# A change to a kernel

A Trainium2 kernel in raw Bass. Each change is traced through the code before it is run; then its result is given, and at the end why.

## The inputs

From the reference program:

~~~python
kernel_name = 'mk_sandwich_d4_jaxref_r8_a27c64'
~~~

The reference program's inputs, by name, type and shape:

~~~text
L0_attn_x: float32 [4, 512, 128]
L0_attn_w_qkv: float32 [384, 128]
L0_attn_w_proj: float32 [128, 128]
L0_attn_b_proj: float32 [128]
L0_attn_rel_bias_table: float32 [32, 16]
L0_ffn_wqkv: float32 [2, 128, 1536]
L0_ffn_q_scale: float32 [2, 64]
L0_ffn_k_scale: float32 [2, 64]
L0_ffn_wo: float32 [2, 512, 128]
L0_ffn_ln_g: float32 [2, 128]
L0_ffn_ln_b: float32 [2, 128]
L0_ffn_w1: float32 [2, 128, 682]
L0_ffn_b1: float32 [2, 682]
L0_ffn_w2: float32 [2, 341, 128]
L0_ffn_b2: float32 [2, 128]
L1_attn_gamma: float32 [128]
L1_attn_beta: float32 [128]
L1_attn_Wqkv: float32 [128, 384]
L1_attn_Wout: float32 [128, 128]
L1_ffn_gate_w: float32 [8, 128]
L1_ffn_gate_b: float32 [8]
L1_ffn_w1: float32 [8, 128, 512]
L1_ffn_b1: float32 [8, 512]
L1_ffn_w3: float32 [8, 128, 512]
L1_ffn_b3: float32 [8, 512]
L1_ffn_w2: float32 [8, 256, 128]
L1_ffn_b2: float32 [8, 128]
L1_ffn_sw1: float32 [128, 512]
L1_ffn_sb1: float32 [512]
L1_ffn_sw3: float32 [128, 512]
L1_ffn_sb3: float32 [512]
L1_ffn_sw2: float32 [256, 128]
L1_ffn_sb2: float32 [128]
L2_attn_w_qkv: float32 [384, 128]
L2_attn_w_proj: float32 [128, 128]
L2_attn_b_proj: float32 [128]
L2_attn_rpe_q_table: float32 [16, 8, 63]
L2_attn_rpe_k_table: float32 [16, 8, 63]
L2_attn_rpe_v_table: float32 [16, 63, 8]
L2_ffn_W1: float32 [8, 512, 128]
L2_ffn_W2: float32 [8, 128, 512]
L2_ffn_Wr: float32 [8, 128]
L3_attn_Wq: float32 [128, 128]
L3_attn_bq: float32 [128]
L3_attn_Wk: float32 [128, 128]
L3_attn_bk: float32 [128]
L3_attn_Wv: float32 [128, 128]
L3_attn_bv: float32 [128]
L3_attn_Wo: float32 [128, 128]
L3_attn_bo: float32 [128]
L3_attn_Wtq: float32 [2, 128]
L3_attn_btq: float32 [2]
L3_attn_Wfq: float32 [128, 2]
L3_attn_bfq: float32 [128]
L3_ffn_W_exp: float32 [128, 512]
L3_ffn_b_exp: float32 [512]
L3_ffn_up_weights: float32 [9, 256, 2, 2]
L3_ffn_up_bias: float32 [512]
L3_ffn_down_weights: float32 [9, 256, 2, 2]
L3_ffn_W_con: float32 [512, 128]
L3_ffn_b_con: float32 [128]
L3_ffn_down_bias: float32 [128]
~~~

## The kernel

This version passes the check below. Parts that the changes do not touch are left out, as marked.

~~~python
from contextlib import ExitStack
import numpy as np
import concourse.bass as bass
from concourse import mybir
F32 = mybir.dt.float32
ALU = mybir.AluOpType
ACT = mybir.ActivationFunctionType
AX = mybir.AxisListType.X
P = 128
D = 128
B = 4
N = 512
NT = N // P
T = B * NT
RING = 2 * NT
LN_EPS = 1e-5
# ... lines 17 to 43 left out
class Chain:
# ... lines 45 to 49 left out
    def wait(self):
        self.eng.wait_ge(self.sem, self.n)
    def link(self, ins):
        self.mark(ins)
        self.wait()
class LayerNorm:
    def __init__(self, s, half, tiles=NT, name="ln"):
# ... lines 57 to 64 left out
    def statistics(self, v, chain, src, n=NT, eps=LN_EPS):
        for t in range(n):
            chain.mark(v.bn_stats(self.stats[:, t, :], src(t)))
        chain.wait()
        for t in range(n):
            chain.mark(v.bn_aggr(self.mv[:, t, :], self.stats[:, t, :]))
        chain.wait()
        v.tensor_scalar(self.veps[:, 0:n], self.mv[:, 0:n, 1], eps, None, ALU.add).then_inc(self.var_ready, 1)
        self.n += 1
    def normalize(self, v, chain, src, dst, n=NT):
        v.wait_ge(self.rstd_ready, self.n)
        for t in range(n):
            chain.mark(v.tensor_scalar(dst(t), src(t), self.mv[:, t, 0:1], self.rstd[:, t:t + 1],
                                       ALU.subtract, ALU.mult))
# ... lines 79 to 83 left out
class RowNorm:
# ... lines 85 to 92 left out
    def statistics(self, v, chain, k, src):
        i = k % 2
        for t in range(NT):
            chain.mark(v.bn_stats(self.stats[:, i, t, :], src(t)))
        chain.wait()
        for t in range(NT):
            chain.mark(v.bn_aggr(self.mv[:, i, t, :], self.stats[:, i, t, :]))
        chain.wait()
        if k >= 2:
            v.wait_ge(self.rstd_ready, k - 1)
        v.tensor_scalar(self.veps[:, i, :], self.mv[:, i, :, 1], LN_EPS, None, ALU.add).then_inc(self.var_ready, 1)
    def normalize(self, v, chain, k, src, dst):
        i = k % 2
        v.wait_ge(self.rstd_ready, k + 1)
        for t in range(NT):
            chain.mark(v.tensor_scalar(dst(t), src(t), self.mv[:, i, t, 0:1], self.rstd[:, i, t:t + 1], ALU.subtract, ALU.mult))
# ... lines 109 to 112 left out
    def pipeline(self, v, chain, src, dst, ready, free=None):
        for b in range(B + 1):
            if b < B:
                self.statistics(v, chain, b, lambda t: src(b, t))
            if b:
                if free is not None and b >= 3:
                    v.wait_ge(free, b - 2)
                self.normalize(v, chain, b - 1, lambda t: src(b - 1, t), lambda t: dst(b - 1, t))
                chain.wait()
# ... lines 122 to 166 left out
def l0_attn(nc, xs, c, w, scratch):
# ... lines 168 to 170 left out
    with ExitStack() as ctx:
        s = Stage(nc, ctx, "l0a")
        ln = RowNorm(s, c["half"])
# ... lines 174 to 211 left out
        with nc.Block() as block:
# ... lines 213 to 263 left out
            def _(v):
# ... lines 265 to 300 left out
                def normalize(g, b, h):
                    r, o = rd[:, b % 2, :].unsqueeze(2), ps_q[b % 2].rearrange("p (t w) -> p t w", w=VW)
                    v.wait_ge(m["ot_ps"], g + 1)
                    v.reciprocal(r, o[:, :, HD:HD + 1]).then_inc(m["pool"], 1)
                    v.wait_ge(m["pool"], g + 1)
                    v.tensor_tensor(ao[:, b * NT:(b + 1) * NT, bass.ds(h * HD, HD)], o[:, :, 0:HD],
                                    r.broadcast_to([P, NT, HD]), ALU.mult).then_inc(m["o_done"], 1)
# ... lines 308 to 311 left out
                def late(j, i, first):
# ... lines 313 to 316 left out
                    if e == NT - 1 and not (first and g < 0):
                        normalize(i * (2 * B) + g, g % B, i * 2 + g // B)
# ... lines 319 to 334 left out
                for b in range(B + 1):
                    if b < B:
                        v.wait_ge(m["y_ps"], b + 1)
                        ch.link(v.tensor_tensor(y[:, b % 2, :, :], (ps_x, ps_s[0])[b % 2][:, :].rearrange("p (t d) -> p t d", d=D),
                                                bproj[:, :].unsqueeze(1).broadcast_to([P, NT, D]), ALU.add))
                        v.sem_inc(m["y_ready"], 1)
                        ln.statistics(v, ch, B + b, lambda t: y[:, b % 2, t, :])
                    if b:
                        ln.normalize(v, ch, B + b - 1, lambda t: y[:, (b - 1) % 2, t, :], lambda t: zb[:, (b - 1) % 2, t, :])
                        ch.wait()
                        xb = xs[:, (b - 1) * NT:b * NT, :]
                        ch.mark(v.tensor_tensor(xb, xb, zb[:, (b - 1) % 2, :, :], ALU.add))
                ch.wait()
# ... lines 348 to 389 left out
            def _(pe):
# ... lines 391 to 427 left out
                def transposes(n, j, half):
                    pe.wait_ge(m["p_ready"], n + 1)
                    if half is not None:
# ... lines 431 to 450 left out
                    e = j - L0_TR_LAG
                    if not (first and e < 0) and e < 2 * UNITS:
                        transposes(i * (2 * UNITS) + e, e % (2 * UNITS), None if first and e < 4 else i * UNITS + e // 2 - 1)
                    g, e = divmod(j - L0_PV_LAG, NT)
                    if e == NT - 1 and not (first and g < 0) and g < 2 * B:
                        if g % B == 0:
                            pe.wait_ge(m["vh_ready"], i * 2 + g // B + 1)
                        values(i * (2 * B) + g, g % B, g // B % 2)
                    g, e = divmod(j - L0_OT_LAG, NT)
                    if e == NT - 1 and not (first and g < 0):
                        by_query(i * (2 * B) + g, g % B)
                def turn(i, first):
                    for j in range(2 * UNITS):
                        if j % UNITS == 0:
                            pe.wait_ge(turn_loaded[j // UNITS], i * (16 * LOADS) + 16 * LOADS)
                        scores(i * (2 * UNITS) + j, j, j // UNITS)
                        late(j, i, first)
                turn(0, True)
                with pe.Fori(1, HEADS // 2) as i:
                    turn(i, False)
                for j in range(2 * UNITS, 2 * UNITS + L0_OT_LAG):
                    late(j, HEADS // 2 - 1, False)
                pe.wait_ge(m["o_done"], HEADS * B)
                for b in range(B + 1):
                    if b < B:
                        if b >= 2:
                            pe.wait_ge(m["aoT_ready"], b - 1)
                        for t in range(NT):
                            last = pe.transpose((ps_t, ps_s[1])[b % 2][:, tile(t)], ao[:, b * NT + t, :], ident[:, :])
                        last.then_inc(m["at_ps"], 1)
                    if b:
                        pe.wait_ge(m["aoT_ready"], b)
                        if b >= 3:
                            pe.wait_ge(m["y_ready"], b - 2)
                        for t in range(NT):
                            last = pe.matmul((ps_x, ps_s[0])[(b - 1) % 2][:, tile(t)], aoT[:, (b - 1) % 2, tile(t)], wT[:, 3, :], start=True, stop=True)
                        last.then_inc(m["y_ps"], 1)
def l0_scratch(nc):
    return {"qk3": nc.dram_tensor("l0_qk3", (2, 3, P, T * P), BF16).ap(),
            "tbd": nc.dram_tensor("l0_bias", (HEADS, REL), F32).ap()}
F_HEADS, F_HD, F_WIN = 8, 64, 64
F_DEPTH = 2
F_HID = 341
F_INNER = F_HEADS * F_HD
F_PAIRS = F_HEADS // 2
F_CHUNKS = [(j, min(P, F_HID - j)) for j in range(0, F_HID, P)]
F_WINDOWS = N // F_WIN
F_GROUP = 4
F_STEPS = NT * F_HEADS // F_GROUP
F_VW = F_HD + 1
QK_SCALE = 8.0
def rotary_tables():
    half = np.arange(0, F_HD, 2, dtype=np.float32)
    inv = (np.float32(1.0) / np.power(np.float32(10000.0), half / np.float32(F_HD))).astype(np.float32)
    t = np.arange(N, dtype=np.float32)
    fr = np.concatenate([t[:, None] * inv[None, :]] * 2, axis=1).astype(np.float64)
    base = ((half + np.float32(0.4 * F_HD)) / np.float32(1.4 * F_HD)).astype(np.float64)
    scale = base[None, :] ** ((t - N // 2) / (F_WIN // 2))[:, None].astype(np.float64)
    scale = np.concatenate([scale, scale], axis=1)
    sign = np.where(np.arange(F_HD) < F_HD // 2, -1.0, 1.0)[None, :]
    tabs = [np.cos(fr) * scale * QK_SCALE, sign * np.sin(fr) * scale * QK_SCALE, np.cos(fr) / scale, sign * np.sin(fr) / scale]
    return np.stack(tabs).astype(np.float32)
def window_mask():
    i, c = np.arange(P)[:, None] % F_WIN, np.arange(P)[None, :]
    inner = (c >= i) & (c <= i + F_WIN)
    first = inner & ((np.arange(P)[:, None] >= F_WIN) | (c >= F_WIN))
    return np.stack([np.where(m, 0.0, NEG) for m in (inner, first)], axis=1).astype(np.float32)
F_SIDE = [
    (-8, 0, "shift", 0), (-8, 0, "q", 0), (-8, 1, "k", 0), (-7, 1, "v", 0),
    (-6, 0, "q", 1), (-6, 1, "k", 1), (-5, 0, "qT", 0), (-5, 0, "kT", 0), (-5, 1, "v", 1),
    (-4, 0, "q", 2), (-4, 1, "k", 2), (-3, 0, "qT", 1), (-3, 0, "kT", 1), (-3, 1, "v", 2),
    (-2, 0, "q", 3), (-2, 1, "k", 3), (-1, 0, "qT", 2), (-1, 0, "kT", 2), (-1, 1, "v", 3),
    (1, 0, "qT", 3), (1, 0, "kT", 3),
    (4, 0, "oT", 0), (6, 0, "oT", 1), (8, 0, "oT", 2), (10, 0, "oT", 3),
    (12, 0, "rT", 0), (13, 0, "h", 0), (15, 0, "hnT", 0),
# ... lines 526 to 532 stand in the diff
    STEPS = LB * F_STEPS
    side, agenda, count = {}, {}, [0, 0]
    for step in range(F_FIRST, STEPS - F_STEPS + F_LAST + 1):
        for part in range(2):
            for offset, at, what, t in F_SIDE:
                lb, off = divmod(step - offset, F_STEPS)
                if off == 0 and at == part and 0 <= lb < LB:
                    bank = sum(count) % 2
                    side[lb, what, t] = (bank, count[bank])
                    count[bank] += 1
                    agenda.setdefault((step, part), []).append((lb, what, t))
    with ExitStack() as ctx:
        s = Stage(nc, ctx, "l0f")
        ln = LayerNorm(s, c["half"])
        first = RowNorm(s, c["half"], "first")
        r = s.sb("r", [P, T, D])
        wqkv = s.sb("wqkv", [P, F_DEPTH, 3 * F_INNER])
        wo = s.sb("wo", [P, F_DEPTH, F_PAIRS, D])
        w1 = s.sb("w1", [P, F_DEPTH, 2 * F_HID])
        w2 = s.sb("w2", [P, F_DEPTH, len(F_CHUNKS), D])
        b1 = s.sb("b1", [P, F_DEPTH, 2, len(F_CHUNKS)])
        b2 = s.sb("b2", [P, F_DEPTH, D])
        gb = s.sb("gamma_beta", [P, F_DEPTH, 2])
        qks = s.sb("qk_scale", [P, F_DEPTH, 2, F_HD])
        cs = s.sb("cos_scaled", [P, F_DEPTH, 2, NT, F_HD])
        sn = s.sb("sin_scaled", [P, F_DEPTH, 2, NT, F_HD])
        maskf = s.sb("mask_f32", [P, 2, P])
        mask = s.sb("mask", [P, 2, P], BF16)
        identb = s.sb("identb", [P, P], BF16)
        hT = s.sb("hT", [P, N])
        h1T = s.sb("h1T", [P, N])
        raw = s.sb("raw", [P, 2, 16, F_HD])
        sq = s.sb("sq", [P, 16, F_HD])
        ss = s.sb("ss", [P, 2, 16])
        rn = s.sb("rn", [P, 2, 16])
        ct = s.sb("ct", [P, 2, 16, F_HD])
        st = s.sb("st", [P, 2, 16, F_HD])
        qk = s.sb("qk", [P, 2, 16, F_HD])
        qT = s.sb("qT", [P, 2, F_PAIRS, N])
        kT = s.sb("kT", [P, 2, F_PAIRS, F_WIN + N])
        vw = s.sb("vw", [P, 2, F_WINDOWS, F_HEADS, F_VW])
        mx = s.sb("mx", [P, 2, 2, 2])
        sd = s.sb("sd", [P, 2, 2, 2, P])
        pT = s.sb("pT", [P, 2, F_GROUP, P])
        rr = s.sb("rr", [P, 2, F_GROUP])
        on = s.sb("on", [P, 2, 2, F_GROUP, F_HD])
        oT = s.sb("oT", [P, 2, F_PAIRS, P])
        ht = s.sb("ht", [P, NT, D])
        hn = s.sb("hn", [P, NT, D])
        hnT = s.sb("hnT", [P, N])
        ge = s.sb("ge", [P, len(F_CHUNKS), N])
        hid = s.sb("hid", [P, len(F_CHUNKS), N])
        rot = sq
        ps_side = [s.ps(f"ps_side{i}", [P, N]) for i in range(2)]
        ps_s = s.ps("ps_s", [P, 2, 512])
        ps_p = s.ps("ps_p", [P, 512])
        ps_o = s.ps("ps_o", [P, 2, 512])
        ps_w = s.ps("ps_w", [P, N])
        names = ("tab_loaded qkv_loaded loaded consts_ready r_ready side_ps0 side_ps1 side_read0 side_read1 sq_ready ss_ready rn_ready ct_ready st_ready "
                 "sum_ready qk_ready s_ps mx_ready sd_ready t_ps p_ready o_ps rr_ready on_ready wo_ps v_shifted "
                 "r1_ready hn_ready zeroed dve")
        m = {n: s.sem(n) for n in names.split()}
        side_ps, side_read = [m["side_ps0"], m["side_ps1"]], [m["side_read0"], m["side_read1"]]
        ident = c["ident"]
        tile = lambda t: slice(t * P, (t + 1) * P)
        H = F_HD // 2
        ROT = 2 * 2 * NT * F_HD
        def written(eng, lb, what, t=0):
            bank, n = side[lb, what, t]
            eng.wait_ge(side_ps[bank], n + 1)
            return ps_side[bank]
        def read(ins, lb, what, t=0):
            ins.then_inc(side_read[side[lb, what, t][0]], 1)
        def taken(eng, lb, what, t=0):
            bank, n = side[lb, what, t]
            eng.wait_ge(side_read[bank], n + 1)
# ... lines 609 to 613 left out
        def due(step, offset):
            lb, off = divmod(step - offset, F_STEPS)
            return lb if off == 0 and 0 <= lb < LB else None
        def group(step):
            lb, g = divmod(step, F_STEPS)
            return lb, g // 2, g % 2, step % 2
        with nc.Block() as block:
            REST = 1 + F_DEPTH * (4 + 3 * len(F_CHUNKS))
            @block.sync
            def _(sp):
                def ld(dst, src, sem=m["loaded"]):
                    sp.dma_start(dst, src).then_inc(sem, 16)
                ld(rot[:, :, :].rearrange("p a d -> p (a d)")[:, 0:ROT].rearrange("p (k t d) -> p k t d", k=4, d=F_HD),
                   w["rotary"].rearrange("k (t p) d -> p k t d", p=P), m["tab_loaded"])
                for l in range(F_DEPTH):
                    ld(qks[:, l, 0, :], w["q_scale"][l].partition_broadcast(P), m["tab_loaded"])
                    ld(qks[:, l, 1, :], w["k_scale"][l].partition_broadcast(P), m["tab_loaded"])
                for l in range(F_DEPTH):
                    ld(wqkv[:, l, :], w["wqkv"][l], m["qkv_loaded"])
                ld(maskf[:, :, :], w["window_mask"], m["tab_loaded"])
                ld(w1[:, :, :], w["w1"].rearrange("l p n -> p l n"))
                for l in range(F_DEPTH):
                    ld(wo[:, l, :, :], w["wo"][l].rearrange("(a p) d -> p a d", p=P))
                    ld(b2[:, l, :], w["b2"][l].partition_broadcast(P))
                    ld(gb[:, l, 0:1], w["ln_g"][l].rearrange("(p a) -> p a", a=1))
                    ld(gb[:, l, 1:2], w["ln_b"][l].rearrange("(p a) -> p a", a=1))
                    for j, (o, k) in enumerate(F_CHUNKS):
                        ld(w2[0:k, l, j, :], w["w2"][l][o:o + k, :])
                        for i in range(2):
                            ld(b1[0:k, l, i, j:j + 1], w["b1"][l][i * F_HID + o:i * F_HID + o + k].rearrange("(p a) -> p a", a=1))
                for lb in range(LB):
                    u = lb % 2
                    for t in range(NT):
                        taken(sp, lb, "v", t)
                    if lb == 0:
                        sp.wait_ge(m["zeroed"], 2)
                    sp.dma_start(vw[F_WIN:P, u, 0::2, :, :], vw[0:F_WIN, u, 1::2, :, :]).then_inc(m["v_shifted"], 16)
                    sp.dma_start(vw[0:F_WIN, u, 2::2, :, :], vw[F_WIN:P, u, 1:F_WINDOWS - 1:2, :, :]).then_inc(m["v_shifted"], 16)
            @block.gpsimd
            def _(g):
                g.memset(vw[0:F_WIN, :, 0, :, :], 0.0).then_inc(m["zeroed"], 1)
                g.memset(vw[:, :, 1::2, :, F_HD:F_VW], 1.0).then_inc(m["zeroed"], 1)
                first.powers(g, B)
                norms = 0
                g.wait_ge(m["consts_ready"], 1)
                for step in steps():
                    for offset, t in F_ROTATE.items():
                        lb = due(step, offset)
                        if lb is None:
                            continue
                        l, n, u = lb // B, lb * NT + t, t % 2
                        taken(g, lb, "q", t)
                        taken(g, lb, "k", t)
                        if n >= 2:
                            g.wait_ge(m["sum_ready"], n - 1)
                        by_kind = lambda x: x.rearrange("p (i h) d -> p i h d", i=2)
                        g.tensor_tensor(by_kind(ct[:, u, :, :]), by_kind(raw[:, u, :, :]),
                                        cs[:, l, :, t, :].unsqueeze(2).broadcast_to([P, 2, 8, F_HD]), ALU.mult).then_inc(m["ct_ready"], 1)
                        if n >= 2:
                            g.wait_ge(m["qk_ready"], n - 1)
                        for e in range(2):
                            last = g.tensor_tensor(by_kind(st[:, u, :, e * H:(e + 1) * H]), by_kind(raw[:, u, :, (1 - e) * H:(2 - e) * H]),
                                                   sn[:, l, :, t, e * H:(e + 1) * H].unsqueeze(2).broadcast_to([P, 2, 8, H]), ALU.mult)
                        last.then_inc(m["st_ready"], 1)
                    for offset, t in F_ROTATE.items():
                        lb = due(step, offset + 1)
                        if lb is None:
                            continue
                        n, u = lb * NT + t, t % 2
                        g.wait_ge(m["ss_ready"], n + 1)
# ... lines 684 to 690 stand in the diff
                    lb = due(step, F_FINAL)
                    if lb is not None and lb >= LB - B:
                        ln.powers(g, norms + 1, start=norms)
                        norms += 1
            @block.vector
            def _(v):
                ch = Chain(v, m["dve"])
                ch.mark(v.memset(hT[D // 2:P, 0:1], 0.0))
                ch.mark(v.memset(h1T[D // 2:P, 0:1], 0.0))
                ch.mark(v.memset(kT[:, :, :, 0:F_WIN], 0.0))
                first.pipeline(v, ch, lambda b, t: xs[:, b * NT + t, :], lambda b, t: r[:, b * NT + t, :], m["r_ready"])
                v.wait_ge(m["tab_loaded"], 16 * (2 + 2 * F_DEPTH))
                ch.mark(v.tensor_copy(mask[:, :, :], maskf[:, :, :]))
                ch.mark(v.tensor_copy(identb[:, :], ident[:, :]))
                tabs = rot[:, :, :].rearrange("p a d -> p (a d)")[:, 0:ROT].rearrange("p (i k t d) -> p i k t d", i=2, k=2, d=F_HD)
                for l in range(F_DEPTH):
                    for i in range(2):
                        ch.mark(v.tensor_tensor(cs[:, l, i, :, :], tabs[:, i, 0, :, :],
                                                qks[:, l, i, :].unsqueeze(1).broadcast_to([P, NT, F_HD]), ALU.mult))
                        for e in range(2):
                            ch.mark(v.tensor_tensor(sn[:, l, i, :, e * H:(e + 1) * H], tabs[:, i, 1, :, e * H:(e + 1) * H],
                                                    qks[:, l, i, (1 - e) * H:(2 - e) * H].unsqueeze(1).broadcast_to([P, NT, H]), ALU.mult))
                ch.wait()
                v.sem_inc(m["consts_ready"], 1)
                scored = ps_s[:, :, 0:2 * P].rearrange("p e (a k) -> p e a k", a=2)
                for step in steps():
                    u = step % 2
                    if step == 0:
                        v.wait_ge(m["loaded"], 16 * REST)
                    if live(step):
                        v.wait_ge(m["s_ps"], step + 1)
                        v.tensor_reduce(mx[:, u, :, :], scored, AX, ALU.max).then_inc(m["mx_ready"], 1)
                    for offset, t in F_ROTATE.items():
                        lb = due(step, offset + 2)
                        if lb is not None:
                            n, k = lb * NT + t, t % 2
                            v.wait_ge(m["rn_ready"], n + 1)
                            v.wait_ge(m["sum_ready"], n + 1)
                            if t >= 2:
                                taken(v, lb, "qT", t - 2)
                                taken(v, lb, "kT", t - 2)
                            elif lb:
                                taken(v, lb - 1, "qT", t + 2)
                                taken(v, lb - 1, "kT", t + 2)
                            v.tensor_tensor(qk[:, k, :, :], st[:, k, :, :], rn[:, k, :].unsqueeze(2).broadcast_to([P, 16, F_HD]),
                                            ALU.mult).then_inc(m["qk_ready"], 1)
                    if live(step):
                        v.wait_ge(m["mx_ready"], step + 1)
                        if step >= 2:
                            v.wait_ge(m["t_ps"], step - 1)
                        v.tensor_tensor(sd[:, u, :, :, :], scored, mx[:, u, :, :].unsqueeze(3).broadcast_to([P, 2, 2, P]),
                                        ALU.subtract).then_inc(m["sd_ready"], 1)
                    lb = due(step, F_OUT)
                    if lb is not None:
                        l, b = lb // B, lb % B
                        rb = r[:, b * NT:(b + 1) * NT, :]
                        ch.link(v.tensor_tensor(rb, rb, b2[:, l, :].unsqueeze(1).broadcast_to([P, NT, D]), ALU.add))
                        bank = written(v, lb, "y")
                        read(v.tensor_tensor(rb, rb, bank[:, :].rearrange("p (t d) -> p t d", d=D), ALU.add), lb, "y")
                        taken(v, lb, "y")
                        v.sem_inc(m["r_ready"], 1)
                    lb = due(step, F_SUM)
                    if lb is not None:
                        b = lb % B
                        rb = r[:, b * NT:(b + 1) * NT, :]
                        v.wait_ge(m["wo_ps"], (lb + 1) * NT)
                        v.tensor_tensor(rb, rb, ps_w[:, :].rearrange("p (t d) -> p t d", d=D), ALU.add).then_inc(m["r1_ready"], 1)
                    for offset, t in F_ROTATE.items():
                        lb = due(step, offset + 1)
                        if lb is not None:
                            n, k = lb * NT + t, t % 2
                            v.wait_ge(m["sq_ready"], n + 1)
                            ch.link(v.tensor_reduce(ss[:, k, :], sq[:, :, :], AX, ALU.add))
                            v.tensor_scalar(ss[:, k, :], ss[:, k, :], 1e-24, None, ALU.max).then_inc(m["ss_ready"], 1)
                    if live(step - 2):
                        n = step - 2
                        lb, t, hq, k = group(n)
                        o = ps_o[:, k, 0:F_GROUP * F_VW].rearrange("p (h d) -> p h d", d=F_VW)
                        v.wait_ge(m["o_ps"], n + 1)
                        v.reciprocal(rr[:, k, :].unsqueeze(2), o[:, :, F_HD:F_VW]).then_inc(m["rr_ready"], 1)
                        v.wait_ge(m["rr_ready"], n + 1)
                        if n // 2 >= 2:
                            taken(v, (n // 2 - 2) // NT, "oT", (n // 2 - 2) % NT)
                        v.tensor_tensor(on[:, n // 2 % 2, hq, :, :], o[:, :, 0:F_HD],
                                        rr[:, k, :].unsqueeze(2).broadcast_to([P, F_GROUP, F_HD]), ALU.mult).then_inc(m["on_ready"], 1)
                    for offset, t in F_ROTATE.items():
                        lb = due(step, offset + 1)
                        if lb is not None:
                            n, k = lb * NT + t, t % 2
# ... lines 780 to 790 stand in the diff
                    for lb, what, t in agenda.get((step, 0), []) + agenda.get((step, 1), []):
                        if what == "a":
                            l, (o, k) = lb // B, F_CHUNKS[t]
                            bank = written(v, lb, "a", t)
                            taken(v, lb, "g", t)
                            read(v.scalar_tensor_tensor(out=hid[0:k, t, :], in0=bank[0:k, :], scalar=b1[0:k, l, 0, t:t + 1],
                                                        in1=ge[0:k, t, :], op0=ALU.add, op1=ALU.mult), lb, "a", t)
                    lb = due(step, F_FINAL)
                    if lb is not None and lb >= LB - B:
                        b = lb % B
                        x = lambda t: r[:, b * NT + t, :]
                        ln.statistics(v, ch, x)
                        ln.normalize(v, ch, x, lambda t: hn[:, t, :])
                        ch.wait()
                        xb = xs[:, b * NT:(b + 1) * NT, :]
                        ch.link(v.tensor_tensor(xb, xb, hn[:, :, :], ALU.add))
            @block.scalar
            def _(a):
                def shifted(dst, bank):
                    a.copy(dst[0:D // 2, :], bank[0:D // 2, :])
                    return a.copy(dst[D // 2:P, 1:N], bank[D // 2:P, 0:N - 1])
                def side_reads(step, part):
                    for lb, what, t in agenda.get((step, part), []):
                        l, n, u = lb // B, lb * NT + t, t % 2
                        if what == "shift":
                            read(shifted(hT, written(a, lb, what)), lb, what)
                        if what in ("q", "k"):
                            i = "qk".index(what)
                            bank = written(a, lb, what, t)
                            if i == 0 and n >= 2:
                                a.wait_ge(m["ct_ready"], n - 1)
                                a.wait_ge(m["st_ready"], n - 1)
                            read(a.copy(raw[:, u, 8 * i:8 * i + 8, :], bank[:, :].rearrange("p (h d) -> p h d", d=F_HD)), lb, what, t)
                            if i == 1:
                                taken(a, lb, "q", t)
                                taken(a, lb, "k", t)
                                if n >= 1:
                                    a.wait_ge(m["ss_ready"], n)
                                else:
                                    a.wait_ge(m["consts_ready"], 1)
                                a.activation(sq[:, :, :], raw[:, u, :, :], ACT.Square).then_inc(m["sq_ready"], 1)
                        if what == "v":
                            bank = written(a, lb, what, t)
                            if lb >= 2:
                                a.wait_ge(m["o_ps"], (lb - 1) * F_STEPS)
                            read(a.copy(vw[:, lb % 2, 2 * t + 1, :, 0:F_HD], bank[:, :].rearrange("p (h d) -> p h d", d=F_HD)), lb, what, t)
                        if what == "qT":
                            bank = written(a, lb, what, t)
                            read(a.copy(qT[:, lb % 2, :, tile(t)], bank[:, :].rearrange("p (a n) -> p a n", n=P)), lb, what, t)
                        if what == "kT":
                            bank = written(a, lb, what, t)
                            read(a.copy(kT[:, lb % 2, :, F_WIN + t * P:F_WIN + (t + 1) * P],
                                        bank[:, :].rearrange("p (a n) -> p a n", n=P)), lb, what, t)
                        if what == "oT":
                            bank = written(a, lb, what, t)
                            if n >= 2:
                                a.wait_ge(m["wo_ps"], n - 1)
                            read(a.copy(oT[:, u, :, :], bank[:, :].rearrange("p (a n) -> p a n", n=P)), lb, what, t)
                        if what == "rT":
                            read(shifted(h1T, written(a, lb, what)), lb, what)
                        if what == "h":
                            bank = written(a, lb, what)
                            read(a.copy(ht[:, :, :], bank[:, :].rearrange("p (t d) -> p t d", d=D)), lb, what)
                        if what == "hnT":
                            bank = written(a, lb, what)
                            read(a.activation(hnT[:, :], bank[:, :], ACT.Identity, bias=gb[:, l, 1:2], scale=gb[:, l, 0:1]), lb, what)
                        if what == "g":
                            k = F_CHUNKS[t][1]
                            bank = written(a, lb, what, t)
                            read(a.activation(ge[0:k, t, :], bank[0:k, :], ACT.Gelu, bias=b1[0:k, l, 1, t:t + 1]), lb, what, t)
                def exponentials(n):
                    u = n % 2
                    a.wait_ge(m["t_ps"], n + 1)
                    if n >= 2:
                        a.wait_ge(m["o_ps"], n - 1)
                    a.activation(pT[:, u, :, :], ps_p[:, :].rearrange("p (h n) -> p h n", n=P), ACT.Exp).then_inc(m["p_ready"], 1)
                for step in steps():
                    if step == 0:
                        a.wait_ge(m["loaded"], 16 * REST)
                    side_reads(step, 0)
                    if live(step - 1):
                        exponentials(step - 1)
                    side_reads(step, 1)
            @block.tensor
            def _(pe):
                def side_work(step, part):
                    for lb, what, t in agenda.get((step, part), []):
                        l, b = lb // B, lb % B
                        num, n = side[lb, what, t]
# ... lines 880 to 882 left out
                        if what in ("shift", "rT"):
# ... lines 884 to 889 left out
                        if what in ("q", "k", "v"):
                            i = "qkv".index(what)
                            taken(pe, lb, "shift")
# ... lines 893 to 907 left out
                        if what == "h":
                            taken(pe, lb, "rT")
                            for i in range(NT):
                                last = pe.transpose(bank[:, tile(i)], h1T[:, tile(i)], ident[:, :])
                        if what == "hnT":
                            pe.wait_ge(m["hn_ready"], lb + 1)
                            for i in range(NT):
                                last = pe.transpose(bank[:, tile(i)], hn[:, i, :], ident[:, :])
                        if what in ("a", "g"):
                            taken(pe, lb, "hnT")
                            o, k = F_CHUNKS[t]
                            o += F_HID * (what == "g")
                            last = pe.matmul(bank[0:k, :], w1[:, l, o:o + k], hnT[:, :], start=True, stop=True)
                        if what == "y":
                            for q in range(len(F_CHUNKS)):
                                taken(pe, lb, "a", q)
# ... lines 924 to 928 left out
                def scores(n):
                    lb, t, hq, u = group(n)
                    if hq == 0:
                        taken(pe, lb, "qT", t)
                        taken(pe, lb, "kT", t)
# ... lines 934 to 968 left out
                def project(n):
                    lb, t = n // NT, n % NT
                    taken(pe, lb, "oT", t)
# ... lines 972 to 992 left out
def l1_attn(nc, xs, c, w):
    with ExitStack() as ctx:
# ... lines 995 to 1013 left out
        ln = LayerNorm(s, c["half"])
# ... lines 1015 to 1027 left out
        with nc.Block() as block:
# ... lines 1029 to 1045 left out
            def _(v):
                ch = Chain(v, dve)
                ch.link(v.memset(va[:, :, :, D:D + 1], 1.0))
                def row_sums(b):
                    norm_x.statistics(v, ch, b, lambda t: xs[:, b * NT + t, :])
                def rows(b):
                    norm_x.normalize(v, ch, b, lambda t: xs[:, b * NT + t, :], lambda t: z[:, b * NT + t, :])
                    ch.wait()
                    norm_z.statistics(v, ch, b, lambda t: z[:, b * NT + t, :])
                def inputs(b):
                    norm_z.normalize(v, ch, b, lambda t: z[:, b * NT + t, :], lambda t: zn[:, b * NT + t, :])
                    ch.wait()
# ... lines 1058 to 1077 left out
                def attention(b):
                    for i in range(2):
                        v.wait_ge(o_ready, 2 * b + i + 1)
                        o, r = ps_o[i], rden[:, 2 * i:2 * i + 2, :]
                        ch.link(v.tensor_scalar(r, o[:, :, D:D + L1_HEADS], DENOM_EPS, None, ALU.add))
                        ch.link(v.reciprocal(r, r))
# ... lines 1084 to 1089 left out
                def residual(b):
                    v.wait_ge(y_ready, b + 1)
                    ch.link(v.tensor_tensor(y[:, b % 2, :, :], ps_y[:, :, :], z[:, b * NT:(b + 1) * NT, :], ALU.add))
                    ln.statistics(v, ch, lambda t: y[:, b % 2, t, :])
                def last_norm(b):
                    ln.normalize(v, ch, lambda t: y[:, b % 2, t, :], lambda t: yn[:, t, :])
                    ch.wait()
                    xb = xs[:, b * NT:(b + 1) * NT, :]
                    ch.link(v.tensor_tensor(xb, xb, yn[:, :, :], ALU.add))
# ... lines 1099 to 1196 left out
class Router:
# ... lines 1198 to 1218 left out
    def split(self, v, ch, b):
        cols = slice(b * N, (b + 1) * N)
        v.wait_ge(self.zT_ready, b + 1)
        ch.link(high_part(v, self.zT_masked[:, cols], self.zT[:, cols]))
        v.tensor_copy(self.zT_high[:, cols], self.zT_masked[:, cols])
        v.tensor_tensor(self.zT_low[:, cols], self.zT[:, cols], self.zT_masked[:, cols], ALU.subtract).then_inc(self.parts_ready, 1)
    def tokens(self, v, ch, xs, weights):
        for b in range(B + 1):
            if b < B:
                self.norm.statistics(v, ch, b, lambda t: xs[:, b * NT + t, :])
            if b:
                if b >= 3:
                    v.wait_ge(self.t_ready, b - 2)
                self.norm.normalize(v, ch, b - 1, lambda t: xs[:, (b - 1) * NT + t, :], lambda t: self.zb[:, (b - 1) % 2, t, :])
                ch.wait()
# ... lines 1234 to 1239 left out
    def route(self, v, ch, ps_gate, gate_b=None, gate_b_loaded=None, normalize=False):
# ... lines 1241 to 1243 left out
        ch.link(v.tensor_reduce(mx, ps_gate, AX, ALU.max))
        v.tensor_tensor(sc, ps_gate, bc(mx), ALU.subtract).then_inc(self.shift_ready, 1)
        v.wait_ge(self.exp_ready, 1)
        ch.link(v.tensor_reduce(mx, sc, AX, ALU.add))
        ch.link(v.reciprocal(mx, mx))
        ch.link(v.tensor_tensor(sc, sc, bc(mx), ALU.mult))
        ranked = self.scores
        if gate_b is not None:
            ranked = self.biased
            v.wait_ge(gate_b_loaded, 16)
            ch.link(v.tensor_tensor(ranked[:, :, :], sc, gate_b[:, :].unsqueeze(1).broadcast_to([P, T, E]), ALU.add))
        for t in range(T):
            ch.mark(v.max(self.top[:, t, :], ranked[:, t, :]))
        ch.wait()
        for t in range(T):
            ch.mark(v.max_index(self.idx[:, t, :], self.top[:, t, :], ranked[:, t, :]))
        ch.wait()
        ch.link(v.tensor_copy(self.idxf[:, :, :], self.idx[:, :, :]))
        iota = self.c["iota8"][:, :].unsqueeze(1).broadcast_to([P, T, E])
        ch.mark(v.tensor_tensor(sel, iota, self.idxf[:, :, 0:1].broadcast_to([P, T, E]), ALU.is_equal))
        ch.link(v.tensor_tensor(self.biased[:, :, :], iota, self.idxf[:, :, 1:2].broadcast_to([P, T, E]), ALU.is_equal))
        ch.link(v.tensor_tensor(sel, sel, self.biased[:, :, :], ALU.add))
        ch.mark(v.memset(self.comb[:, :, E:E + 1], 1.0))
        ch.link(v.tensor_tensor(self.comb[:, :, 0:E], sc, sel, ALU.mult))
        if normalize:
            ch.link(v.tensor_reduce(mx, self.comb[:, :, 0:E], AX, ALU.add))
            ch.link(v.reciprocal(mx, mx))
            ch.link(v.tensor_tensor(self.comb[:, :, 0:E], self.comb[:, :, 0:E], bc(mx), ALU.mult))
# ... lines 1272 to 1292 left out
class Finish:
    def __init__(self, v, ch, ln, xs, acc, yn):
        self.v, self.ch, self.ln, self.xs, self.acc, self.yn = v, ch, ln, xs, acc, yn
    def statistics(self, b):
        self.ln.statistics(self.v, self.ch, lambda t: self.acc[:, b * NT + t, :])
    def add(self, b):
        self.ln.normalize(self.v, self.ch, lambda t: self.acc[:, b * NT + t, :], lambda t: self.yn[:, t, :])
        self.ch.wait()
        xb = self.xs[:, b * NT:(b + 1) * NT, :]
        self.ch.link(self.v.tensor_tensor(xb, xb, self.yn[:, :, :], ALU.add))
# ... lines 1303 to 1306 left out
def l1_ffn(nc, xs, c, w):
    H = w["w2"].shape[1]
    with ExitStack() as ctx:
        s = Stage(nc, ctx, "l1f")
        r = Router(s, c)
        ln = LayerNorm(s, c["half"])
# ... lines 1313 to 1346 left out
        with nc.Block() as block:
# ... lines 1348 to 1408 left out
            def _(v):
# ... lines 1410 to 1471 left out
                for b in range(B + 1):
# ... lines 1473 to 1477 left out
                    if b:
                        v.wait_ge(acc_done, B * E + b)
                        end.statistics(b - 1)
# ... lines 1481 to 1586 left out
def butterfly(eng, ch, src, dst, t, wts, st, transposed):
# ... lines 1588 to 1592 left out
    ch.link(eng.tensor_tensor(t1, b, wb, ALU.mult))
    ch.link(eng.tensor_tensor(dst, t[:, 0, :], t[:, 1, :], ALU.add))
def l2_ffn(nc, xs, c, w, fold, w3):
    F = w["W1"].shape[1]
    FC = F // P
    with ExitStack() as ctx:
        s = Stage(nc, ctx, "l2f")
        r = Router(s, c)
        ln = LayerNorm(s, c["half"])
# ... lines 1602 to 1628 left out
        with nc.Block() as block:
# ... lines 1630 to 1666 left out
            def _(v):
# ... lines 1668 to 1676 left out
                r.route(v, ch, ps_gate, None, normalize=True)
# ... lines 1678 to 1700 left out
                for b in range(B):
# ... lines 1702 to 1705 left out
                    end.statistics(b)
# ... lines 1707 to 1844 left out
def l2_attn(nc, xs, c, w, scratch):
# ... lines 1846 to 1848 left out
    with ExitStack() as ctx:
        s = Stage(nc, ctx, "l2a")
        ln = RowNorm(s, c["half"])
# ... lines 1852 to 1892 left out
        with ExitStack() as prep, nc.Block() as block:
# ... lines 1894 to 1981 left out
            def _(v):
# ... lines 1983 to 1990 left out
                ch.wait()
                ch.mark(v.tensor_scalar(ext[:, GRP:GRP + R_N], rel[:, 0, :], rel[:, 0, last:last + 1], None, ALU.subtract))
                ch.mark(v.tensor_scalar(shifts[:, GRP:GRP + R_N], rel[:, 1, :], rel[:, 1, 0:1], None, ALU.subtract))
                ch.wait()
# ... lines 1995 to 1997 left out
                ch.wait()
                v.sem_inc(m["tab_ready"], 1)
                for b in range(B):
# ... lines 2001 to 2012 left out
                    ch.link(v.tensor_copy(parts[:, b % 2, 0, 1, :], res[:, b % 2, 0, :]))
                    v.tensor_tensor(parts[:, b % 2, 0, 2, :], res[:, b % 2, 0, :], parts[:, b % 2, 0, 1, :], ALU.subtract).then_inc(m["q_lo"], 1)
                    if b == 0:
# ... lines 2016 to 2022 left out
                        ch.wait()
                        v.sem_inc(m["spread_ready"], 1)
                    if b == B - 1:
                        v.wait_ge(m["gam_ready"], 1)
                        ch.link(v.tensor_tensor(gres[:, :], ps_g[:, :], gparts[:, 0, :], ALU.subtract))
                        ch.link(v.tensor_copy(gparts[:, 1, :], gres[:, :]))
# ... lines 2029 to 2152 left out
        with nc.Block() as block:
# ... lines 2154 to 2301 left out
            def _(v):
# ... lines 2303 to 2330 left out
                def normalize(n):
                    h, half = n // 2, n % 2
                    v.wait_ge(m["u_ps"], n + 1)
                    v.reciprocal(rr[:, n % 2, :], ps_u[:, 2 * GRP:]).then_inc(m["rr_ready"], 1)
                    v.wait_ge(m["rr_ready"], n + 1)
                    v.tensor_tensor(ao[:, :, :].rearrange("p (b t) d -> p b t d", b=B)[:, :, 2 * half:2 * half + 2, h * HD:(h + 1) * HD],
                                    ps_u[:, 0:2 * GRP].rearrange("p (t b d) -> p b t d", t=2, d=HD),
                                    rr[:, n % 2, :].rearrange("p (t b) -> p b t", t=2).unsqueeze(3).broadcast_to([P, B, 2, HD]),
                                    ALU.mult).then_inc(m["o_done"], 1)
                for t in range(L2_STEPS + 16):
# ... lines 2341 to 2346 left out
                    if t % 4 == 3 and 0 <= (t - 15) // 4 < 2 * HEADS:
                        normalize((t - 15) // 4)
                v.wait_ge(m["w_loaded"], 48)
                for b in range(B + 1):
                    if b < B:
# ... lines 2352 to 2354 left out
                        ch.wait()
                        v.sem_inc(m["y_ready"], 1)
                        ln.statistics(v, ch, B + b, lambda t: y[:, b, tile(t)])
                    if b:
                        ln.normalize(v, ch, B + b - 1, lambda t: y[:, b - 1, tile(t)], lambda t: yn[:, b - 1, tile(t)])
                        ch.wait()
                        xb = xs[:, (b - 1) * NT:b * NT, :]
                        ch.mark(v.tensor_tensor(xb, xb, yn[:, b - 1, :].rearrange("p (t d) -> p t d", d=D), ALU.add))
                ch.wait()
# ... lines 2364 to 2535 left out
def l3_attn(nc, xs, c, w):
# ... lines 2537 to 2540 left out
    with ExitStack() as ctx:
        s = Stage(nc, ctx, "l3a")
        ln = LayerNorm(s, c["half"])
# ... lines 2544 to 2602 left out
        with nc.Block() as block:
# ... lines 2604 to 2649 left out
            def _(v):
                ch = Chain(v, m["dve"])
                def phases(b):
# ... lines 2653 to 2657 left out
                    ch.link(v.tensor_tensor(qsq[:, tiles, :], qp[:, tiles, :], qp[:, tiles, :], ALU.mult))
                    ch.link(v.tensor_reduce(nrm[:, tiles], qsq[:, tiles, :], AX, ALU.add))
# ... lines 2660 to 2666 left out
                for b in range(B + 1):
                    if b < B:
                        first.statistics(v, ch, b, lambda t: xs[:, b * NT + t, :])
                    if b:
                        first.normalize(v, ch, b - 1, lambda t: xs[:, (b - 1) * NT + t, :], lambda t: z[:, (b - 1) * NT + t, :])
                        ch.wait()
# ... lines 2673 to 2682 left out
                def distances(b, t):
# ... lines 2684 to 2687 left out
                    ch.link(v.scalar_tensor_tensor(out=near[u][:, 0:L], in0=sq[u][:, 1, 0:L], scalar=2.0 ** 24,
# ... lines 2689 to 2691 left out
                def variance(b):
                    v.wait_ge(m["tot_ps"], b + 1)
                    ch.link(v.tensor_reduce(tot[:, :], ps_m[:, 16:16 + 2 * NT].rearrange("p (a t) -> p a t", a=2), AX, ALU.add))
                    ch.link(v.tensor_scalar(mean[:, :], tot[:, 0:1], 1.0 / M, None, ALU.mult))
                    ch.link(v.tensor_tensor(var[:, :], tot[:, 0:1], mean[:, :], ALU.mult))
                    ch.link(v.tensor_tensor(var[:, :], tot[:, 1:2], var[:, :], ALU.subtract))
                    v.tensor_scalar(var[:, :], var[:, :], 1.0 / (M - 1.0), 0.0, ALU.mult, ALU.max).then_inc(m["var_ready"], 1)
                def threshold(b):
                    v.wait_ge(m["std_ready"], b + 1)
                    ch.link(v.scalar_tensor_tensor(out=thr[b % 2][:, :], in0=std[:, :], scalar=THRESHOLD_FACTOR, in1=mean[:, :],
                                                   op0=ALU.mult, op1=ALU.add))
                def masked(b, t):
# ... lines 2704 to 2707 left out
                    ch.link(v.scalar_tensor_tensor(out=pen[u][:, 0:L], in0=dist[b % 2][:, t, 0:L], scalar=thr[b % 2][:, 0:1],
# ... lines 2709 to 2725 left out
                def residual(b):
                    v.wait_ge(m["y_ps"], b + 1)
                    v.wait_ge(m["phase_added"], b + 1)
                    ch.wait()
# ... lines 2730 to 2733 left out
                    ch.wait()
                    v.sem_inc(m["y_read"], 1)
                    ln.statistics(v, ch, lambda t: y[b % 2][:, t, :])
                def finish(b):
                    ln.normalize(v, ch, lambda t: y[b % 2][:, t, :], lambda t: yn[:, t, :])
                    ch.wait()
                    xb = xs[:, b * NT:(b + 1) * NT, :]
                    ch.link(v.tensor_tensor(xb, xb, yn[:, :, :], ALU.add))
# ... lines 2742 to 2944 left out
def l3_ffn(nc, xs, c, w, fold):
    H, S, HC = fold.width, fold.stages, fold.chunks
    with ExitStack() as ctx:
        s = Stage(nc, ctx, "l3f")
        ln = LayerNorm(s, c["half"])
# ... lines 2950 to 2969 left out
        with nc.Block() as block:
# ... lines 2971 to 2980 left out
            def _(v):
                ch = Chain(v, dve)
                for b in range(B):
                    x = lambda t: xs[:, b * NT + t, :]
                    ln.statistics(v, ch, x)
# ... lines 2986 to 2990 left out
                    ln.normalize(v, ch, x, lambda t: zb[:, t, :])
                    ch.wait()
# ... lines 2993 to 2999 left out
                for b in range(B):
# ... lines 3001 to 3006 left out
                    end.statistics(b)
# ... lines 3008 to 3084 left out
        xs = s.sb("xs", [P, T, D])
# ... lines 3086 to 3117 left out
~~~

## The check

Each version is built for the chip and then run in the instruction-level simulator with its race detector on. The run must end, and the outputs must be finite and agree with the reference within bounds. A version can fail by a data race, a semaphore race, a deadlock, NaN or inf, wrong values, a read of memory that it has not written, or a refusal by the build. The simulator fills memory that was never written with NaN and refuses most reads of bytes that still belong to an earlier tile. The race detector takes semaphore waits and drains, with what follows from them, as order. Queue order serves between TensorE's matmuls and transposes, except in the row-tile case below; on another engine it does not order a compute instruction's write after an earlier compute instruction's read, whatever the distance. It also counts as data races, when nothing orders them, two engines on one PSUM bank and 32-partition quadrant, reads included; two matmuls from different row tiles of one tiling mode into one bank and quadrant; and two Pool instructions in which different Q7 cores both read or both write the same 16 partitions, the cores being counted from each operand's start partition. A wait on an engine's compute instruction covers its earlier compute instructions. Most reads of SBUF or PSUM bytes last written under another tensor's name are refused, padding included.

## Change 1, to the kernel above

~~~diff
--- before.py
+++ after.py
@@ -526,7 +526,7 @@
     (16, 0, "g", 0), (16, 1, "g", 1), (16, 1, "g", 2), (17, 0, "a", 0), (17, 1, "a", 1), (17, 1, "a", 2),
     (19, 1, "y", 0)]
 F_ROTATE = {-8: 0, -6: 1, -4: 2, -2: 3}
-F_SUM, F_MLP_LN, F_OUT, F_FINAL = 11, 14, 20, 21
+F_SUM, F_MLP_STATS, F_MLP_LN, F_OUT, F_FINAL = 11, 13, 14, 20, 21
 F_FIRST, F_LAST = -8, F_FINAL
 def l0_ffn(nc, xs, c, w):
     LB = F_DEPTH * B
@@ -684,7 +684,7 @@
                         if n >= 2:
                             g.wait_ge(m["qk_ready"], n - 1)
                         g.tensor_tensor(rn[:, u, :], ss[:, u, :], c["half"][:, :], ALU.pow).then_inc(m["rn_ready"], 1)
-                    lb = due(step, F_MLP_LN)
+                    lb = due(step, F_MLP_STATS)
                     if lb is not None:
                         ln.powers(g, norms + 1, start=norms)
                         norms += 1
@@ -780,11 +780,13 @@
                             v.wait_ge(m["ct_ready"], n + 1)
                             v.wait_ge(m["st_ready"], n + 1)
                             v.tensor_tensor(st[:, k, :, :], ct[:, k, :, :], st[:, k, :, :], ALU.add).then_inc(m["sum_ready"], 1)
+                    lb = due(step, F_MLP_STATS)
+                    if lb is not None:
+                        taken(v, lb, "h")
+                        ln.statistics(v, ch, lambda t: ht[:, t, :])
                     lb = due(step, F_MLP_LN)
                     if lb is not None:
-                        taken(v, lb, "h")
                         h = lambda t: ht[:, t, :]
-                        ln.statistics(v, ch, h)
                         ln.normalize(v, ch, h, lambda t: hn[:, t, :])
                         ch.wait()
                         v.sem_inc(m["hn_ready"], 1)
~~~

### Trace

1. Hunks in order.
 - Constants: `F_MLP_STATS = 13` is added beside `F_MLP_LN = 14`, `F_FINAL = 21`.
 - Pool: the MLP call `ln.powers(g, norms + 1, start=norms)` is now due at offset 13 instead of 14. It touches `ln`'s variance and rstd buffers, `var_ready` and `rstd_ready`.
 - Vector: `taken(v, lb, "h")` and `ln.statistics` over `ht` move to offset 13. `ln.normalize` into `hn` and the `hn_ready` increment stay at 14. No buffer, bank or shape is new.

2. Constants. F_STEPS = NT * F_HEADS // F_GROUP = 4*8/4 = 8 and LB = 8. `due(step, offset)` gives lb when step - offset = 8*lb. Offset 13 therefore falls at steps 13, 21, 29, ..., 69; offset 14 at 14, 22, ..., 70; offset 21 at 21, 29, ..., 77. Offsets 13 and 21 are both 5 modulo 8, while 14 is 6. The step range ends at 64 - 8 + 21 = 77, so every one is visited.

3. Can the earlier `taken(v, lb, "h")` hang at step 13? The agenda has `(13, 0, "h", 0)`, which ScalarE copies in `side_reads(13, 0)`: `read(a.copy(ht[:, :, :], ...))`. In that part ScalarE first copies qT 1 and kT 1 of lb 2 (offset -3). Their source `qk` for tile 1 is made by Vector at offset -6 + 2 = -4, one step earlier. PE's h transposes wait `taken(pe, lb, "rT")`, whose source follows `r1_ready`, posted by Vector at offset 11. Vector has also posted `sd_ready` for step 13 before it waits. No printed wait on this path needs later Vector work. PE's step loop is left out, so its exact interleaving is unseen; the printed waits show no cycle.

4. Can Pool stall at step 13? Before `ln.powers`, Pool handles offset+1 = -3 (t = 2): `g.wait_ge(m["ss_ready"], n + 1)`. Vector makes that `ss` in the F_ROTATE offset+1 loop, ahead of the new statistics. Vector's `ct_ready` and `st_ready` for that tile come from Pool at step 12. The rstd for step 14's normalize is thus requested a step earlier, and this closes.

5. Is `ht` still intact at step 14? The next `h` copy is for lb 1 at step 21. It depends through rT on `r1_ready` of lb 1, which Vector posts at step 19, after the step 14 normalize and its `ch.wait()`. The overwrite is ordered.

6. First trips of `ln`: step 13 statistics, n = 1; step 14 `v.wait_ge(self.rstd_ready, self.n)`, then normalize. Step 21 statistics, n = 2; step 22 normalize. `lb >= LB - B` keeps F_FINAL off for lb 0 to 3, i.e. steps 21, 29, 37, 45. The single set of `stats`, `mv`, `veps`, `rstd` suffices through step 46.

7. Step 53: 53 - 13 = 40, so F_MLP_STATS has lb 5; 53 - 21 = 32, so F_FINAL has lb 4, which passes `lb >= 4`. Does anything separate the two uses of `ln`? Vector order at this step:
 - MLP: `v.tensor_scalar(self.veps[:, 0:n], ...).then_inc(self.var_ready, 1)`, n = 6.
 - F_MLP_LN is not due (53 - 14 = 39). The agenda has no "a" (17 is 1 modulo 8).
 - FINAL: `ln.statistics(v, ch, x)` rewrites `stats`, `mv` and then the same `veps[:, 0:4]`, n = 7.
 The only waits inside are `chain.wait()`, on Vector's own `dve` semaphore. They order the Vector rewrites after Vector's earlier work, but say nothing of Pool.

8. Who reads `veps` meanwhile? Pool at step 53 calls the MLP `ln.powers` and then the FINAL one. The body is left out, but `rstd_ready` and rstd can come only from the variance that `var_ready` announces. Vector's wait on `rstd_ready` is in `normalize`, which now follows the second `veps` write. Nothing between the two writes makes Vector wait for Pool's first power. The engines run independently and synchronize only through semaphores, as the Trainium skill's architecture page states. Pool's read and Vector's second write are therefore unordered. The old placement had a normalize after every statistics, closing exactly this.

9. Values too: at step 54 `ln.normalize(v, ch, h, ...)` for lb 5 waits n = 7, already met, and uses `mv` and rstd of the FINAL rows of lb 4. `hn` for lb 5 would be wrong, likewise lb 6 and lb 7 at steps 62 and 70. The counts still match, as Pool makes its two calls in the same order, so nothing hangs there.

10. Ranking. The unordered Pool read against the Vector rewrite of `veps` at step 53 exists on every schedule, because no semaphore joins them, and is met before outputs are compared. Wrong values from the overwritten statistics come second. The forecast is a data race on `ln.veps` in `l0_ffn`.

Verdict before the run: it fails with a data race (chance of passing: 3 in 100).

### Result

The version failed with a data race.

~~~text
RaceCondition: Single-core race (core 0)
WRITE(l0f_ln_var_eps) without proper synchronization with prior op READ(l0f_ln_var_eps) which is Pool instruction #185, but this WRITE is only synchronized with Pool instructions through #183.
Prior Instruction I-3077 :  PL TensorTensor wait:S[l0f_ln_var_ready]>=6 out=[dt.float32@l0f_ln_rstd_set:[[4, 128], [1, 4]]] in=[dt.float32@l0f_ln_var_eps_set:[[4, 128], [1, 4]], dt.float32@top_c_half_set:[[16, 128], [1, 4]]] op=AluOpType.pow  update:S[l0f_ln_rstd_ready]++1
Current Instruction I-4288 : DVE TensorScalarPtr wait:S[l0f_dve]>=177 out=[dt.float32@l0f_ln_var_eps_set:[[4, 128], [1, 4]]] in=[dt.float32@l0f_ln_mean_var_set+1:[[8, 128], [2, 4]], 0.00001] op0=AluOpType.add reverse0=False op1=AluOpType.bypass reverse1=False apply_transpose=False is_tensor_scalar_addr=False is_scalar_tensor_tensor=False is_tensor_tensor_scan=False negate_second_output=False  update:S[l0f_ln_var_ready]++1
~~~

## Trying a fix

Steps 7 and 8 found it: Pool #185 (`wait:S[l0f_ln_var_ready]>=6`) reads `l0f_ln_var_eps`, which FINAL's I-4288, ordered only through #183, rewrites. Running MLP statistics after FINAL keeps each FINAL pair unbroken; Pool's identical, count-based calls need no swap.

~~~diff
--- before.py
+++ after.py
@@ -781,8 +781,4 @@
                             v.wait_ge(m["st_ready"], n + 1)
                             v.tensor_tensor(st[:, k, :, :], ct[:, k, :, :], st[:, k, :, :], ALU.add).then_inc(m["sum_ready"], 1)
-                    lb = due(step, F_MLP_STATS)
-                    if lb is not None:
-                        taken(v, lb, "h")
-                        ln.statistics(v, ch, lambda t: ht[:, t, :])
                     lb = due(step, F_MLP_LN)
                     if lb is not None:
@@ -807,4 +803,8 @@
                         xb = xs[:, b * NT:(b + 1) * NT, :]
                         ch.link(v.tensor_tensor(xb, xb, hn[:, :, :], ALU.add))
+                    lb = due(step, F_MLP_STATS)
+                    if lb is not None:
+                        taken(v, lb, "h")
+                        ln.statistics(v, ch, lambda t: ht[:, t, :])
             @block.scalar
             def _(a):
~~~

At step 53 FINAL takes n = 6, waits for `rstd_ready` and finishes its reads before the MLP statistics take n = 7; step 54 normalizes those same rows. Steps 61 and 69 repeat this, and step 77 has FINAL alone. No buffer or semaphore is added. The remaining risk is a hang at `taken(v, lb, "h")`, since PE's step loop is left out, but the printed waits show no cycle. Chance of passing: 93 in 100.

The patched version passed the check.

The pass shows that FINAL first, then MLP statistics, works with Pool's lines untouched, and that the early wait on `h` does not hang in the simulator; the patched version was not run on a chip. The patch cures the fault and keeps statistics at offset 13. At steps 53, 61 and 69 it gives up starting them before FINAL's wait on Pool. That Pool's two calls need no swap rests on the left-out body of `powers`; their printed lines are the same, and the pass bears it out.

## Why change 1 failed

A single-buffered object shared by two engines may be rewritten only after a wait that covers the other engine's read. In `l0_ffn`, before the change, each `ln.statistics` was followed in its own block by `ln.normalize`, whose `v.wait_ge(self.rstd_ready, self.n)` gave that order.

A chip would be expected to compute wrong values too (not run): the architecture page says engines synchronize only through semaphores, and step 54 would normalize lb 5 with FINAL's `mv` in any case.

The trace in hindsight. The forecast was right, and steps 7 and 8 decided it.

Step 8 inferred the left-out body of `powers`; the message settles it, as Pool's `pow` reads `var_eps` and increments `rstd_ready`. Step 3 left PE's interleaving open, and step 5 relied on PE's left-out wait after `r1_ready`. The failing run stopped on the race and does not prove either, though the patched version keeps the same early statistics and passes.

The second fault, step 9's wrong statistics for lb 5, 6 and 7, was not seen in a run, since the race came first. The patched version lacks it, because FINAL's normalize finishes before the MLP statistics begin.

To carry over. When a producer is moved away from its consumer, as statistics from normalize here, list every step at which another user of the same single-buffered object is due. Check that each rewrite is still ordered after the other engine's read, and that it comes after the last use of the values it replaces.
